# A change to a kernel

A Trainium2 kernel in raw Bass. Each change is traced through the code before it is run; then its result is given, and at the end why.

## The inputs

The reference program's inputs, by name, type and shape:

~~~text
L0_attn_x: float32 [2, 1024, 128]
L0_attn_w_qkv: float32 [384, 128]
L0_attn_w_out: float32 [128, 128]
L0_attn_b_out: float32 [128]
L0_ffn_Wg: float32 [128, 8]
L0_ffn_w1: float32 [128, 512]
L0_ffn_w2: float32 [512, 128]
L1_attn_in_proj_w: float32 [512, 128]
L1_attn_in_proj_b: float32 [512]
L1_attn_conv_w: float32 [256, 1, 4]
L1_attn_conv_b: float32 [256]
L1_attn_x_proj_w: float32 [40, 256]
L1_attn_dt_proj_w: float32 [256, 8]
L1_attn_dt_proj_b: float32 [256]
L1_attn_A_log: float32 [256, 16]
L1_attn_D_param: float32 [256]
L1_attn_out_proj_w: float32 [128, 256]
L1_attn_out_proj_b: float32 [128]
L1_ffn_w_up: float32 [512, 128]
L1_ffn_w_down: float32 [128, 512]
~~~

## The kernel

This version passes the check below. Parts that the changes do not touch are left out, as marked.

~~~python
from contextlib import ExitStack
import concourse.bass as bass
from concourse import mybir
F32 = mybir.dt.float32
BF16 = mybir.dt.bfloat16
ALU = mybir.AluOpType
ACT = mybir.ActivationFunctionType
AX = mybir.AxisListType
P = 128
CH = 512
TPC = CH // P
LN_EPS = 1e-5
# ... lines 13 to 15 left out
def macaron_kernel(nc, x_in, w_qkvT, w_outT, b_out, Wg, w1, w2, in_wT, in_b, conv_w, conv_b,
                   xp_wT, dt_wT, dt_b, A_log, D_param, op_wT, op_b, upT, downT, out):
    B, L, D = x_in.shape
    T = B * L
    NT = T // P
    NC = T // CH
    TPB = L // P
    E = Wg.shape[1]
    DFF = w1.shape[1]
    KB = DFF // P
    H, HD, WIN = 16, 8, 64
    JG = 4
    HPG = H // JG
# ... lines 29 to 36 left out
    with ExitStack() as ctx:
# ... lines 38 to 41 left out
        x = sb("x", [P, NT * D])
# ... lines 43 to 45 left out
        wg = sb("wg", [P, E])
# ... lines 47 to 49 left out
        wdn = sb("wdn", [P, KB, P])
# ... lines 51 to 60 left out
        ident = sb("ident", [P, P])
# ... lines 62 to 79 left out
        xnT = sb("xnT", [P, 2 * CH])
        xn, xT = xnT[:, 0:CH], xnT[:, CH:2 * CH]
# ... lines 82 to 93 left out
        hT = home(0, KB, CH)
        hsq = home(2048, KB, CH)
        aw = home(4096, DFF)
        ssum = home(7104, CH)
        top = sb("top", [P, TPC, 8])
# ... lines 99 to 120 left out
        ssub = g[:, 0, :].rearrange("p (j n) -> p j n", j=JG)
        pT = g[:, 1, :].rearrange("p (j n) -> p j n", j=JG)
# ... lines 123 to 132 left out
        bk01 = ctx.enter_context(nc.psum_tensor("bk01", [P, 1024], F32))
        bk2345 = ctx.enter_context(nc.psum_tensor("bk2345", [P, 2048], F32))
        bk23, bk45 = bk2345[:, 0:1024], bk2345[:, 1024:2048]
        bank = [bk01[:, 0:512], bk01[:, 512:1024], bk23[:, 0:512], bk23[:, 512:1024]]
        bk67 = ctx.enter_context(nc.psum_tensor("bk67", [P, 1024], F32))
        psT, bank5 = bk45[:, 0:512], bk45[:, 512:1024]
        psG, psQ = bk67[:, 0:512], bk67[:, 512:1024]
        psD = [psQ, bank5]
# ... lines 141 to 152 left out
        def layer_norm_semaphores(name, ternary=False):
            return {
# ... lines 155 to 158 left out
                "xn": sem(name + "_xn"),
                "xpose": sem(name + "_xpose"),
            }
        class Ffn:
            def __init__(self, name, ternary, w_up, w_down, func):
                self.ternary, self.w_up, self.w_down, self.func = ternary, w_up, w_down, func
                self.ln = layer_norm_semaphores(name, ternary)
                self.xn, self.xpose = self.ln["xn"], self.ln["xpose"]
                self.xT = sem(name + "_xT")
                self.up = sem(name + "_up")
                self.h = sem(name + "_h")
                self.gstep = sem(name + "_gstep")
                self.down = sem(name + "_down")
                self.xupd = sem(name + "_xupd")
# ... lines 173 to 179 left out
                else:
                    self.logit = sem(name + "_logit")
# ... lines 182 to 184 left out
        moe0 = Ffn("moe0", False, w1s, w2s, ACT.Relu)
        moe1 = Ffn("moe1", False, w1s, w2s, ACT.Relu)
        ter0 = Ffn("ter0", True, wup, wdn, ACT.Gelu)
        ter1 = Ffn("ter1", True, wup, wdn, ACT.Gelu)
        at = {k: sem("at_" + k) for k in (
            "full", "free", "qm", "bias", "s", "max", "sub", "p", "pt", "pts", "pv", "rden", "cx", "cxt", "cxs", "op", "xupd")} | layer_norm_semaphores("at")
        m1 = {k: sem("m1_" + k) for k in (
            "xT", "proj", "xb", "tap", "cstep", "conv", "u", "g")} | layer_norm_semaphores("m1")
        m2 = {k: sem("m2_" + k) for k in (
            "xp", "xdbc", "hi", "rest", "mid", "s3", "dt", "delta", "zc", "du0", "du", "B", "dBu", "dBup", "dA", "scan", "hC", "sum", "y", "yg", "op", "xupd", "bias", "hClast")}
# ... lines 195 to 221 left out
        def ln_apply(dve, r, idx, tok0, nt, ternary):
# ... lines 223 to 235 left out
            if not isinstance(idx, int) or idx > 0:
                dve.wait_ge(r["xpose"], idx)
            for i in range(nt):
                last = nc.vector.tensor_scalar(xn[:, i * D:(i + 1) * D], xs(tok0 + i * D, D), mv[:, i, 0:1],
                                               scale[:, i:i + 1], ALU.subtract, ALU.mult)
            last.then_inc(r["xn"], 1)
# ... lines 242 to 251 left out
        class Norm:
            def __init__(self, r, ternary, ready, before):
                self.r, self.ternary, self.ready, self.before = r, ternary, ready, before
            def first(self, dve, c):
                dve.wait_ge(*self.ready(c))
                ln_stats(dve, self.r, c, c * CH, TPC, self.ternary)
            def second(self, dve, c):
                if c == 0 and self.before:
                    dve.wait_ge(*self.before)
                ln_apply(dve, self.r, c, c * CH, TPC, self.ternary)
            def root(self, pool, c):
                ln_pool(pool, self.r, c, TPC, self.ternary)
        n_moe0 = Norm(moe0.ln, False, lambda c: (x_inp[c], 16), None)
        n_at = Norm(at, False, lambda c: (moe0.xupd, c + 1), (moe0.xpose, NC))
        n_moe1 = Norm(moe1.ln, False, lambda c: (at["xupd"], TPC * (c + 1)), (at["xpose"], NC))
        n_ter0 = Norm(ter0.ln, True, lambda c: (moe1.xupd, c + 1), (moe1.xpose, NC))
        n_m1 = Norm(m1, False, lambda c: (ter0.xupd, c + 1), (ter0.xpose, NC))
        n_ter1 = Norm(ter1.ln, True, lambda c: (m2["xupd"], c * CH // L + 1), (m1["xpose"], NC))
        def lead(dve, n):
            n.first(dve, 0)
            n.second(dve, 0)
            n.first(dve, 1)
        def advance(dve, n, following, c):
            if c + 1 < NC:
                n.second(dve, c + 1)
            elif following:
                following.second(dve, 0)
            if c + 2 < NC:
                n.first(dve, c + 2)
            elif following:
                following.first(dve, c + 2 - NC)
        def advance_two(dve, n, following, c):
            if c == 0:
                n.second(dve, 1)
                n.first(dve, 2)
            if c + 2 < NC:
                n.second(dve, c + 2)
            elif following:
                following.second(dve, c + 2 - NC)
            if c + 3 < NC:
# ... lines 292 to 298 stand in the diff
                if f is moe0 and c == 2:
                    thresholds(dve)
                carry_wait_vector()
                for i in range(TPC):
                    last = nc.vector.max(top[:, i, :], psG[:, i * 8:(i + 1) * 8])
                link(last)
                nc.vector.tensor_tensor(topd[:, :, :], top[:, :, :], top[:, :, 0:1].to_broadcast([P, TPC, 8]),
                                        ALU.subtract).then_inc(f.topd, 1)
                dve.wait_ge(f.tope, c + 1)
                link(nc.vector.tensor_reduce(gz[:, 0, :], tope[:, :, :], AX.X, ALU.add))
                link(nc.vector.reciprocal(gz[:, 1, :], gz[:, 0, :]))
                link(nc.vector.tensor_tensor(g12[:, :, :], tope[:, :, 0:2],
                                             gz[:, 1, :].rearrange("p (i o) -> p i o", o=1).to_broadcast([P, TPC, 2]),
                                             ALU.mult))
                link(nc.vector.tensor_tensor(gz[:, 2, :], g12[:, :, 0], g12[:, :, 1], ALU.add))
                link(nc.vector.tensor_scalar(gz[:, 3, :], gz[:, 2, :], F32_EPS, 2.0, ALU.max, ALU.mult))
                link(nc.vector.reciprocal(gz[:, 4, :], gz[:, 3, :]))
                link(nc.vector.tensor_tensor(gn[:, :, :], g12[:, :, :],
                                             gz[:, 4, :].rearrange("p (i o) -> p i o", o=1).to_broadcast([P, TPC, 2]),
                                             ALU.mult))
                nc.vector.tensor_tensor(gs[:, :], gn[:, :, 0], gn[:, :, 1], ALU.add).then_inc(f.scale, 1)
            def mean_square(c):
                dve.wait_ge(f.ssq, c + 1)
                nc.vector.tensor_scalar(gz[:, 0, :], psG[:, 0:TPC], 1.0 / DFF, None, ALU.mult).then_inc(f.gsum, 1)
            def rms(c):
                link = stepper(dve, f.gstep, c * 2)
                dve.wait_ge(f.rms, c + 1)
                link(nc.vector.tensor_scalar(gz[:, 2, :], gz[:, 1, :], RMS_EPS, 2.0, ALU.add, ALU.mult))
                link(nc.vector.reciprocal(gs[:, :], gz[:, 2, :]))
            def update(c):
                dve.wait_ge(f.down, c + 1)
                if not f.ternary:
                    dve.wait_ge(f.scale, c + 1)
                for i in range(TPC):
                    at_ = c * CH + i * D
                    last = nc.vector.scalar_tensor_tensor(out=xs(at_, D), in0=psD[c % 2][:, i * D:(i + 1) * D],
                                                          scalar=gs[:, i:i + 1], in1=xs(at_, D),
                                                          op0=ALU.mult, op1=ALU.add)
                last.then_inc(f.xupd, 1)
            for c in range(NC):
                if f.ternary:
                    advance_two(dve, n, following, c)
                    mean_square(c)
# ... lines 342 to 347 stand in the diff
                update(c)
                if f is moe0 and c == 0:
                    magnitudes(dve)
                if f is moe0 and c >= 2:
                    ternary_weights(dve, c - 2)
        def ffn_pool(pool, f, c):
            for k in range(0, KB, 2):
                pool.wait_ge(f.hsq, c * KB + k + 2)
                nc.gpsimd.tensor_tensor(hsq[:, k, :], hsq[:, k, :], hsq[:, k + 1, :], ALU.add).then_inc(f.sq, 1)
            pool.wait_ge(f.sq, 2 * c + 2)
            if c > 0:
                pool.wait_ge(f.ssq, c)
            nc.gpsimd.tensor_tensor(ssum[:, :], hsq[:, 0, :], hsq[:, 2, :], ALU.add).then_inc(f.ssum, 1)
        def ffn_root(pool, f, c):
            pool.wait_ge(f.gsum, c + 1)
            nc.gpsimd.tensor_tensor(gz[:, 1, :], gz[:, 0, :], half[:, 0:TPC], ALU.pow).then_inc(f.rms, 1)
        def transposes(pe, r, xT_s, idx, before=None):
            pe.wait_ge(r["xn"], idx + 1)
            if idx > 0:
                pe.wait_ge(xT_s, idx)
            elif before:
                pe.wait_ge(*before)
# ... lines 370 to 376 stand in the diff
                    if c > 0:
                        pe.wait_ge(f.topd, c)
                    elif psG_free:
                        pe.wait_ge(*psG_free)
                    if f is moe0 and c == 2:
                        pe.wait_ge(set_dve_step, 1)
                        nc.tensor.matmul(psG[:, 64:66], ones[:, :], asum[:, :], start=True, stop=True)
                    for i in range(TPC):
# ... lines 385 to 404 stand in the diff
                if c > 0:
                    pe.wait_ge(f.gsum, c)
                elif psG_free:
                    pe.wait_ge(*psG_free)
                for i in range(TPC):
                    last = nc.tensor.matmul(psG[:, i:i + 1], ssum[:, i * P:(i + 1) * P], ones[:, 0:1],
                                            start=True, stop=True)
# ... lines 412 to 417 stand in the diff
                    transposes(pe, f.ln, f.xT, c + 1)
                elif following:
                    following(pe)
                down(c)
            if ahead:
                ahead(pe)
            if f.ternary:
                token_sums(NC - 1)
        def copy_xT(act, r, xT_s, idx, used):
            act.wait_ge(r["xpose"], idx + 1)
# ... lines 428 to 440 stand in the diff
                    for k in range(KB):
                        act.wait_ge(f.h, c * KB + k + 1)
                        nc.scalar.activation(hsq[:, k, :], hT[:, k, :], ACT.Square).then_inc(f.hsq, 1)
                if c + 1 < NC:
                    copy_xT(act, f.ln, f.xT, c + 1, (f.up, (c + 1) * KB))
                elif following:
                    following(act)
                if not f.ternary:
                    act.wait_ge(f.topd, c + 1)
                    nc.scalar.activation(tope[:, :, :], topd[:, :, :], ACT.Exp).then_inc(f.tope, 1)
        psO = bk67[:, 0:H * (HD + 1)].rearrange("p (h e) -> p h e", e=HD + 1)
        psP, psX = bk67[:, 160:160 + P], bk67[:, 288:288 + P]
        psPT = [psT, bank5]
        def attn_bias(pool, c):
            pool.wait_ge(w_in, 16 * len(loads))
            pool.wait_ge(at["xn"], c + 1)
            chunk = x[:, c * CH:(c + 1) * CH].rearrange("p (t d) -> p t d", d=D)
            nc.gpsimd.tensor_tensor(chunk, chunk, bo[:, :].rearrange("p (o d) -> p o d", o=1).to_broadcast([P, TPC, D]),
                                    ALU.add).then_inc(at["bias"], 1)
        def attn_queries(pool, c):
            pool.wait_ge(at["free"], 5 * c + 2)
            for a in range(HPG):
                last = nc.gpsimd.tensor_tensor(qm[:, a, c * CH:(c + 1) * CH], qraw[:, :],
                                               qmask[:, a:a + 1].to_broadcast([P, CH]), ALU.mult)
            last.then_inc(at["qm"], 1)
        def attn_vector(dve):
            def soften(t, j):
                s3d = bank[j][:, :].rearrange("p (a k) -> p a k", a=HPG)
                if j == 0:
                    dve.wait_ge(at["s"], t + 1)
                nc.vector.tensor_reduce(smax[:, j * HPG:(j + 1) * HPG], s3d, AX.X, ALU.max).then_inc(at["max"], 1)
                dve.wait_ge(at["max"], t * JG + j + 1)
                m = smax[:, j * HPG:(j + 1) * HPG].rearrange("p (a o) -> p a o", o=1).to_broadcast([P, HPG, P])
                if t > 0:
                    dve.wait_ge(at["pt"], t * JG - JG + j + 1)
                nc.vector.tensor_tensor(ssub[:, j, :].rearrange("p (a k) -> p a k", a=HPG), s3d, m,
                                        ALU.subtract).then_inc(at["sub"], 1)
            def context(t):
                dve.wait_ge(at["pv"], t * JG + JG)
                nc.vector.reciprocal(rden[:, :], psO[:, :, HD]).then_inc(at["rden"], 1)
                dve.wait_ge(at["rden"], t + 1)
                if t > 0:
                    dve.wait_ge(at["cxt"], t)
                nc.vector.tensor_tensor(cx[:, :, :], psO[:, :, 0:HD],
                                        rden[:, :].rearrange("p (h o) -> p h o", o=1).to_broadcast([P, H, HD]),
                                        ALU.mult).then_inc(at["cx"], 1)
            def update(t):
                dve.wait_ge(at["op"], t + 1)
                dve.wait_ge(at["bias"], t // TPC + 1)
                nc.vector.tensor_tensor(xs(t * D, D), psP, xs(t * D, D), ALU.add).then_inc(at["xupd"], 1)
            for t in range(NT):
                c, i = t // TPC, t % TPC
                soften(t, 0)
                soften(t, 1)
                if t > 0:
                    context(t - 1)
                soften(t, 2)
                soften(t, 3)
                if t > 0:
                    update(t - 1)
                if i == 0 and c + 1 < NC:
                    n_at.second(dve, c + 1)
                if i == TPC - 1 and c + 2 < NC:
                    n_at.first(dve, c + 2)
                if t == 2:
                    scan_weights(dve)
                if t == NT - 3:
                    n_moe1.first(dve, 0)
                if t == NT - 2:
# ... lines 510 to 515 stand in the diff
            pe.wait_ge(at["xn"], 1)
            pe.wait_ge(moe0.xT, NC)
            for i in range(TPC):
                last = nc.tensor.transpose(psT[:, i * P:(i + 1) * P], xn[:, i * P:(i + 1) * P], ident[:, :])
            last.then_inc(at["xpose"], 1)
        def take_first(act):
            act.wait_ge(set_attn, 1)
            act.wait_ge(at["xpose"], 1)
            nc.scalar.copy(xw[:, 0, 64:64 + CH], psT).then_inc(at["free"], 1)
        def attn_tensor(pe):
            def transpose_x(c):
                pe.wait_ge(at["xn"], c + 1)
                pe.wait_ge(at["free"], 5 * c)
                for i in range(TPC):
                    last = nc.tensor.transpose(psQ[:, i * P:(i + 1) * P], xn[:, i * P:(i + 1) * P], ident[:, :])
                last.then_inc(at["xpose"], 1)
            def project_q(c):
                pe.wait_ge(at["free"], 5 * c + 1)
                nc.tensor.matmul(psQ, wqkv[:, 0:P], xw[:, c % 2, 64:64 + CH], start=True, stop=True
                                 ).then_inc(at["full"], 1)
            def project_k(c):
                pe.wait_ge(at["free"], 5 * c + 2)
                nc.tensor.matmul(psQ, wqkv[:, P:2 * P], xw[:, c % 2, 64:64 + CH], start=True, stop=True
                                 ).then_inc(at["full"], 1)
            def project_v(c, p):
                pe.wait_ge(at["free"], 5 * c + 3 + p)
                for n in range(4):
                    at_ = (4 * p + n) * 64
                    last = nc.tensor.matmul(psQ[:, n * P:(n + 1) * P], xw[:, c % 2, at_:at_ + P], wqkv[:, 2 * P:3 * P],
                                            start=True, stop=True)
                last.then_inc(at["full"], 1)
            def mask_scores(t, j):
                if t > 0:
                    pe.wait_ge(at["sub"], t * JG - JG + j + 1)
                first = int(t % TPB == 0)
                nc.tensor.matmul(bank[j][:, :].rearrange("p (a k) -> p a k", a=HPG), identb[:, :],
                                 mask1[:, first:first + 1, :].to_broadcast([P, HPG, P]),
                                 start=True, stop=False, skip_group_check=True)
            def scores(t):
                c, b, r = t // TPC, t // TPB, t % TPB
                pe.wait_ge(at["free"], 5 * c + 3)
                if c > 0:
                    pe.wait_ge(at["qm"], c)
                for a in range(HPG):
                    for s in range(2):
                        for j in range(JG):
                            last = nc.tensor.matmul(bank[j][64 * s:64 * s + 64, a * P:(a + 1) * P],
                                                    qm[32 * j:32 * j + 32, a, t * P + 64 * s:t * P + 64 * s + 64],
                                                    kT[32 * j:32 * j + 32, b, r * P + 64 * s:r * P + 64 * s + P],
                                                    start=False, stop=True, skip_group_check=True)
                last.then_inc(at["s"], 1)
            def prob_t(t, j):
                pe.wait_ge(at["p"], t * JG + j + 1)
                if t * JG + j >= 2:
                    pe.wait_ge(at["pts"], t * JG + j - 1)
                for a in range(HPG):
                    last = nc.tensor.transpose(psPT[j % 2][:, a * P:(a + 1) * P], ssub[:, j, a * P:(a + 1) * P],
                                               ident[:, :])
                last.then_inc(at["pt"], 1)
            def values(t, j):
                pe.wait_ge(at["pts"], t * JG + j + 1)
                if j == 0:
                    c, i = t // TPC, t % TPC
                    pe.wait_ge(at["free"], 5 * c + 4 + i // 2)
                    if t > 0:
                        pe.wait_ge(at["xupd"], t)
                for a in range(HPG):
                    h = j * HPG + a
                    for s in range(2):
                        last = nc.tensor.matmul(psO[64 * s:64 * s + 64, h, :],
# ... lines 586 to 591 stand in the diff
            def project(t):
                pe.wait_ge(at["cxs"], t + 1)
                nc.tensor.matmul(psP, cxT[:, :], wo[:, :], start=True, stop=True).then_inc(at["op"], 1)
            pe.wait_ge(w_in, 16 * len(loads))
            pe.wait_ge(moe0.xupd, NC - 1)
            project_q(0)
            project_k(0)
            pe.wait_ge(set_attn, 1)
            for j in range(JG):
                mask_scores(0, j)
            scores(0)
            project_v(0, 0)
            project_v(0, 1)
            for t in range(NT):
                c, i = t // TPC, t % TPC
                ahead = c + 1 < NC
                if ahead and i == 1:
                    transpose_x(c + 1)
                if ahead and i == 2:
                    project_k(c + 1)
                if ahead and i == 3:
                    project_v(c + 1, 1)
                prob_t(t, 0)
                if t > 0:
                    context_t(t - 1)
                prob_t(t, 1)
                if t > 0:
                    project(t - 1)
# ... lines 620 to 625 stand in the diff
                if ahead and i == 2:
                    project_v(c + 1, 0)
                if t + 1 < NT:
# ... lines 629 to 643 stand in the diff
                    act.wait_ge(at["free"], 5 * c - 4)
                    nc.scalar.copy(xw[:, c % 2, 0:64], xw[:, 1 - c % 2, CH:CH + 64])
                act.wait_ge(at["xpose"], c + 1)
                nc.scalar.copy(xw[:, c % 2, 64:64 + CH], psQ).then_inc(at["free"], 1)
            def take_q(c):
                act.wait_ge(at["full"], 4 * c + 1)
                if c == 0:
                    for a in range(HPG):
                        last = nc.scalar.activation(qm[:, a, 0:CH], psQ, ACT.Copy, scale=qmask[:, a:a + 1])
                    last.then_inc(at["free"], 1)
                    return
                if c > 1:
                    act.wait_ge(at["qm"], c - 1)
                nc.scalar.copy(qraw[:, :], psQ).then_inc(at["free"], 1)
            def take_k(c):
                act.wait_ge(at["full"], 4 * c + 2)
                b, r = c // (NC // B), c % (NC // B)
                nc.scalar.copy(kT[:, b, 64 + r * CH:64 + (r + 1) * CH], psQ).then_inc(at["free"], 1)
            def take_v(c, p):
                act.wait_ge(at["full"], 4 * c + 3 + p)
                if c >= 2:
                    act.wait_ge(at["pv"], (c - 1) * TPC * JG)
                nc.scalar.copy(va[:, c % 2, 4 * p:4 * p + 4, :, 0:HD],
                               psQ.rearrange("p (w h e) -> p w h e", w=4, e=HD)).then_inc(at["free"], 1)
            def probs(t, j):
                act.wait_ge(at["sub"], t * JG + j + 1)
                nc.scalar.activation(ssub[:, j, :], ssub[:, j, :], ACT.Exp).then_inc(at["p"], 1)
            def probs_t(t, j):
                act.wait_ge(at["pt"], t * JG + j + 1)
                if t > 0:
                    act.wait_ge(at["pv"], t * JG - JG + j + 1)
                nc.scalar.copy(pT[:, j, :], psPT[j % 2]).then_inc(at["pts"], 1)
            def copy_ctx(t):
                act.wait_ge(at["cxt"], t + 1)
                if t > 0:
                    act.wait_ge(at["op"], t)
                nc.scalar.copy(cxT[:, :], psX).then_inc(at["cxs"], 1)
            take_q(0)
            take_k(0)
            take_v(0, 0)
            take_v(0, 1)
# ... lines 685 to 690 stand in the diff
                probs(t, 1)
                probs_t(t, 0)
                if ahead and i == 1:
                    take_x(c + 1)
                if ahead and i == 2:
                    take_k(c + 1)
                if ahead and i == 3:
                    take_v(c + 1, 1)
                if t > 0:
                    copy_ctx(t - 1)
                probs(t, 2)
                probs_t(t, 1)
                probs(t, 3)
                probs_t(t, 2)
                if ahead and i == 1:
                    take_q(c + 1)
                if ahead and i == 2:
                    take_v(c + 1, 0)
# ... lines 709 to 716 stand in the diff
        xp_of = [bk67, bk01]
        def conv_chunk(dve, c, r):
            link = stepper(dve, m1["cstep"], c * (DC - 2))
            dve.wait_ge(m1["tap"], c + 1)
            acc = cacc[c % 2]
            for k in range(1, DC):
                for h in range(HV):
                    last = nc.vector.scalar_tensor_tensor(out=acc[:, h, :], in0=xb[:, r, h, k:k + CH],
                                                          scalar=cw[:, h, k:k + 1], in1=acc[:, h, :],
                                                          op0=ALU.mult, op1=ALU.add)
                if k < DC - 1:
                    link(last)
            last.then_inc(m1["conv"], 1)
        def ssm1_first(dve):
            conv_chunk(dve, 0, 0)
            n_m1.second(dve, 2)
        def ssm1_vector(dve):
            n_m1.first(dve, 3)
            conv_chunk(dve, 1, 1)
            n_m1.second(dve, 3)
            for c in range(2, NC):
                conv_chunk(dve, c, c % CPB)
        def in_proj(pe, c):
            pe.wait_ge(m1["xT"], c + 1)
            if c == 0:
                pe.wait_ge(ter0.h, NC * KB)
            for k in range(PROJ):
                if c > 0 and k < HV:
                    pe.wait_ge(m1["xb"], (c - 1) * HV + k + 1)
                if c > 0 and k >= HV:
                    pe.wait_ge(m1["g"], (c - 1) * HV + k - HV + 1)
                nc.tensor.matmul(bank[k][:, :], win[:, k * P:(k + 1) * P], xT[:, :],
# ... lines 749 to 759 left out
        def ssm1_tensor(pe):
            for c in range(NC):
                if c > 0:
                    in_proj(pe, c)
                if c + 1 < NC:
                    transposes(pe, m1, m1["xT"], c + 1)
                if c + 2 == NC:
                    x_proj(pe, 0, 0)
        def take_conv_in(act, c):
            r = c % CPB
            if r > 0:
                act.wait_ge(m1["xb"], c * HV)
                for h in range(HV):
                    nc.scalar.copy(xb[:, r, h, 0:DC - 1], xb[:, r - 1, h, CH:CH + DC - 1])
            for h in range(HV):
# ... lines 775 to 777 left out
                nc.scalar.activation(xb[:, r, h, DC - 1:], bank[h][:, :], ACT.Identity,
# ... lines 779 to 787 left out
        def take_gate(act, c):
            for h in range(HV):
                act.wait_ge(m1["proj"], c * PROJ + HV + h + 1)
                nc.scalar.activation(g[:, h, bass.ds(c * CH, CH)], bank[HV + h][:, :], ACT.Silu,
# ... lines 792 to 797 left out
        def ssm1_scalar(act):
            nc.scalar.preload_act_table(ACT.Silu)
            for c in range(NC):
                take_conv_in(act, c)
                take_tap(act, c)
                if c + 1 < NC:
                    copy_xT(act, m1, m1["xT"], c + 1, (m1["proj"], (c + 1) * PROJ))
# ... lines 805 to 812 left out
        def ssm2_vector(dve):
# ... lines 814 to 851 left out
            def out_add(b):
                dve.wait_ge(m2["op"], b + 1)
                dve.wait_ge(m2["bias"], b + 1)
                nc.vector.tensor_tensor(xs(b * L, L), dA[b][:, :], xs(b * L, L), ALU.add).then_inc(m2["xupd"], 1)
            out_add(0)
            n_ter1.first(dve, 0)
# ... lines 858 to 861 left out
            n_ter1.second(dve, 0)
            n_ter1.first(dve, 1)
            out_add(1)
        def ssm2_pool(pool):
# ... lines 866 to 877 left out
            def gate(i):
                b, h = UNITS[i]
                pool.wait_ge(m2["y"], i + 1)
                nc.gpsimd.tensor_tensor(g[:, h, b * L:(b + 1) * L], ysb[:, :], g[:, h, b * L:(b + 1) * L], ALU.mult
                                        ).then_inc(m2["yg"], 1)
# ... lines 883 to 893 left out
            for k in range(STEPS):
# ... lines 895 to 909 left out
                if i > 0 and n == 6:
                    gate(i - 1)
                if i < len(UNITS) - 1 and n == 12:
                    delta_u(i + 1)
        def ssm2_tensor(pe):
            def dt_proj(i):
                b, h = UNITS[i]
                pe.wait_ge(m2["xdbc"], b + 1)
                if i == 0:
                    pe.wait_ge(m1["xT"], NC)
                elif i == 1:
# ... lines 921 to 929 left out
            def take_off(b, n, part):
                pe.wait_ge(part, b + 1)
                for r in range(CPB):
                    last = nc.tensor.matmul(xp_of[b][0:n, r * CH:(r + 1) * CH], minusb[0:n, 0:n],
                                            s3[b][0:n, r * CH:(r + 1) * CH], start=False, stop=True,
                                            skip_group_check=True)
# ... lines 936 to 942 left out
            def spread_B(k):
# ... lines 944 to 950 left out
                elif k == 8 or k == 12:
# ... lines 952 to 957 left out
            def add_skip(i, r):
                b, h = UNITS[i]
                nc.tensor.matmul(bk01[:, r * CH:(r + 1) * CH], diagD[:, h, :],
                                 u[:, h, b * L + r * CH:b * L + (r + 1) * CH],
                                 start=False, stop=False, skip_group_check=True)
            def add_state(k):
# ... lines 964 to 969 left out
                elif k % NS == 0:
                    pe.wait_ge(m2["y"], k // NS)
                for r in range(CPB):
                    last = nc.tensor.matmul(bk01[:, r * CH:(r + 1) * CH], ident[:, :], hC[k % 4][:, r * CH:(r + 1) * CH],
                                            start=(k % NS == 0), stop=(k % NS == NS - 1), skip_group_check=True)
# ... lines 975 to 994 left out
            def out_proj(b):
                pe.wait_ge(m2["scan"], STEPS - 1 + b)
                pe.wait_ge(m2["yg"], (b + 1) * HV)
                for t in range(TPB):
                    for h in range(HV):
                        last = nc.tensor.matmul(dA[b][:, t * P:(t + 1) * P],
                                                g[:, h, b * L + t * P:b * L + (t + 1) * P], wop[:, h, :],
                                                start=(t % TPC == 0 and h == 0), stop=(h == HV - 1),
                                                skip_group_check=True)
# ... lines 1004 to 1009 left out
        def ssm2_scalar(act):
            def take_xdbc(b):
                act.wait_ge(m2["xp"], b + 1)
                act.wait_ge(set_xdbc, 1)
                nc.scalar.copy(xdbc[b][0:KS3 + RK, :], xp_of[b][0:KS3 + RK, :]).then_inc(m2["xdbc"], 1)
            def take_hi(b):
                nc.scalar.copy(s3[b][:, :], xp_of[b][0:KS3, :]).then_inc(m2["hi"], 1)
            def take_mid(b):
                act.wait_ge(m2["rest"], 2 * b + 1)
                nc.scalar.copy(s3[b][0:4 * NS, :], xp_of[b][0:4 * NS, :]).then_inc(m2["mid"], 1)
            def take_lo(b):
                act.wait_ge(m2["rest"], 2 * b + 2)
                nc.scalar.copy(s3[b][0:2 * NS, :], xp_of[b][0:2 * NS, :]).then_inc(m2["s3"], 1)
            def take_z(i):
                act.wait_ge(m2["dt"], i + 1)
                nc.scalar.copy(delta[:, i, :], z_of[i][:, :]).then_inc(m2["zc"], 1)
# ... lines 1026 to 1033 left out
            def take_sum(i):
# ... lines 1035 to 1040 left out
                nc.scalar.copy(ysb[:, :], bk01[:, :]).then_inc(m2["y"], 1)
            def decay(k):
# ... lines 1043 to 1047 left out
                elif k == 1:
# ... lines 1049 to 1086 left out
        def thresholds(dve):
            link = stepper(dve, set_dve_step, 1)
            nc.vector.tensor_scalar(thr[:, 0:2], psG[:, 64:66], 0.5 / (DFF * D), None, ALU.mult)
            link(nc.vector.tensor_scalar(thr[:, 2:4], psG[:, 64:66], -0.5 / (DFF * D), None, ALU.mult))
# ... lines 1091 to 1097 left out
        def scan_weights(dve):
            dve.wait_ge(set_act, 1)
            nc.vector.tensor_scalar(aneg[:, :], aneg[:, :], -1.0, None, ALU.mult)
            for h in range(HV):
                last = nc.vector.tensor_scalar(diagD[:, h, :], ident[:, :], dpar[:, h:h + 1], None, ALU.mult)
            last.then_inc(set_dve, 1)
        first_loads = [
            (wg[:, :], Wg), (w1s[:, :], w1), (w2s[:, :, :], w2.rearrange("(k p) n -> p k n", p=P)),
# ... lines 1106 to 1122 left out
        def _(sp):
# ... lines 1124 to 1153 left out
            for c in range(NC):
                sp.wait_ge(ter1.xupd, c + 1)
# ... lines 1156 to 1159 left out
        def _(pool):
# ... lines 1161 to 1169 left out
            link(nc.gpsimd.memset(ident[:, :], 0.0))
            select(ident[:, :], ALU.not_equal, 1.0, 0, [[-1, P]], 1)
# ... lines 1172 to 1177 left out
            for j in range(JG):
                select(qmask[32 * j:32 * j + 32, :], ALU.is_ge, 0.0, 0, [[-HD, HPG]], 1)
            for j in range(JG):
# ... lines 1181 to 1207 left out
            for c in range(NC):
                n_moe1.root(pool, c)
            nc.gpsimd.memset(xb[:, 0, :, 0:DC - 1], 0.0).then_inc(set_front, 1)
            for c in range(2):
                n_ter0.root(pool, c)
            n_ter0.root(pool, 2)
            pool.wait_ge(moe1.down, NC)
            nc.gpsimd.memset(xdbc[1][:, :], 1.0).then_inc(set_xdbc, 1)
            for c in range(NC):
                ffn_pool(pool, ter0, c)
                if c + 3 < NC:
                    n_ter0.root(pool, c + 3)
                else:
                    n_m1.root(pool, c + 3 - NC)
                ffn_root(pool, ter0, c)
            n_m1.root(pool, NC - 1)
            pool.wait_ge(w_in, 16 * len(loads))
            pool.wait_ge(m1["xn"], NC)
            ssm2_pool(pool)
            for c in range(3):
                n_ter1.root(pool, c)
            for c in range(NC):
                ffn_pool(pool, ter1, c)
                if c + 3 < NC:
                    n_ter1.root(pool, c + 3)
                ffn_root(pool, ter1, c)
        @block.scalar
        def _(act):
            for dst, src in first_loads:
                act.dma_start(dst, src).then_inc(w_moe, 16)
            act.preload_act_table(ACT.Exp)
# ... lines 1239 to 1245 stand in the diff
            ssm1_scalar(act)
            ssm2_scalar(act)
            copy_xT(act, ter1.ln, ter1.xT, 0, (m2["delta"], len(UNITS)))
            ffn_scalar(act, ter1, None)
        @block.vector
        def _(dve):
            dve.wait_ge(set_pool, 1)
# ... lines 1253 to 1259 stand in the diff
            ffn_vector(dve, ter1, n_ter1, None)
        @block.tensor
        def _(pe):
            pe.wait_ge(w_moe, 16 * len(first_loads))
            pe.wait_ge(set_pool, 1)
# ... lines 1265 to 1271 stand in the diff
            pe.wait_ge(set_ssm, 1)
            ssm1_tensor(pe)
            pe.wait_ge(set_dve, 1)
            ssm2_tensor(pe)
            transposes(pe, ter1.ln, ter1.xT, 0)
            ffn_tensor(pe, ter1, None, (m2["xupd"], B), lambda c: (m2["xupd"], B))
def kernel(**inputs):
    import numpy as _np
    import concourse.bacc as _bacc
    from concourse import mybir as _mybir
    from concourse.bass_utils import run_bass_kernel_spmd as _run
    def turned(name):
        return _np.ascontiguousarray(_np.asarray(inputs[name]).T)
    def plain(name):
        return _np.ascontiguousarray(inputs[name])
    def columns(name):
        return _np.ascontiguousarray(_np.asarray(inputs[name]).reshape(-1, P).T)
    conv = plain("L1_attn_conv_w")
    ins = [
        ("x", plain("L0_attn_x")), ("w_qkvT", turned("L0_attn_w_qkv")), ("w_outT", turned("L0_attn_w_out")),
        ("b_out", plain("L0_attn_b_out")), ("Wg", plain("L0_ffn_Wg")), ("w1", plain("L0_ffn_w1")),
        ("w2", plain("L0_ffn_w2")), ("in_wT", turned("L1_attn_in_proj_w")), ("in_b", columns("L1_attn_in_proj_b")),
        ("conv_w", conv.reshape(conv.shape[0], conv.shape[2])), ("conv_b", columns("L1_attn_conv_b")),
        ("xp_wT", turned("L1_attn_x_proj_w")), ("dt_wT", turned("L1_attn_dt_proj_w")),
        ("dt_b", plain("L1_attn_dt_proj_b")), ("A_log", plain("L1_attn_A_log")), ("D_param", columns("L1_attn_D_param")),
        ("op_wT", turned("L1_attn_out_proj_w")), ("op_b", plain("L1_attn_out_proj_b")),
        ("upT", turned("L1_ffn_w_up")), ("downT", turned("L1_ffn_w_down")),
    ]
    nc = _bacc.Bacc("TRN2", target_bir_lowering=False, num_devices=1)
    arrays = {f"in_{n}_dram": a for n, a in ins}
# ... lines 1302 to 1308 left out
~~~

## The check

Each version is built for the chip and then run in the instruction-level simulator with its race detector on. The run must end, and the outputs must be finite and agree with the reference within bounds. A version can fail by a data race, a semaphore race, a deadlock, NaN or inf, wrong values, a read of memory that it has not written, or a refusal by the build. The simulator fills memory that was never written with NaN and refuses most reads of bytes that still belong to an earlier tile.

## Change 1, to the kernel above

~~~diff
--- before.py
+++ after.py
@@ -292,7 +292,7 @@
                 n.first(dve, c + 3)
             elif following:
                 following.first(dve, c + 3 - NC)
-        def ffn_vector(dve, f, n, following, between=None):
+        def ffn_vector(dve, f, n, following, between=None, begun=False):
             def gate(c):
                 link = stepper(dve, f.gstep, c * 8)
                 dve.wait_ge(f.logit, c + 1)
@@ -342,6 +342,9 @@
                     if between and c == NC - 1:
                         between(dve)
                     rms(c)
+                elif begun and c == 0:
+                    n.first(dve, 2)
+                    gate(c)
                 else:
                     advance(dve, n, following, c)
                     gate(c)
@@ -370,7 +373,17 @@
             for i in range(TPC):
                 last = nc.tensor.transpose(psT[:, i * P:(i + 1) * P], xn[:, i * P:(i + 1) * P], ident[:, :])
             last.then_inc(r["xpose"], 1)
-        def ffn_tensor(pe, f, following, psG_free, psD_free, ahead=None):
+        def up_block(pe, f, k):
+            nc.tensor.matmul(bank[k][:, :], f.w_up[:, k * P:(k + 1) * P], xT[:, :],
+                             start=True, stop=True).then_inc(f.up, 1)
+        def down_block(pe, f, c, k):
+            pe.wait_ge(f.h, c * KB + k + 1)
+            for i in range(TPC):
+                last = nc.tensor.matmul(psD[c % 2][:, i * P:(i + 1) * P], hT[:, k, i * P:(i + 1) * P],
+                                        f.w_down[:, k, :], start=(k == 0 and i == 0), stop=(k == KB - 1),
+                                        skip_group_check=True)
+            return last
+        def ffn_tensor(pe, f, following, psG_free, psD_free, ahead=None, begun=False):
             def up(c):
                 pe.wait_ge(f.xT, c + 1)
                 if not f.ternary:
@@ -385,20 +398,17 @@
                         last = nc.tensor.matmul(psG[:, i * 8:(i + 1) * 8], xT[:, i * P:(i + 1) * P], wg[:, :],
                                                 start=True, stop=True)
                     last.then_inc(f.logit, 1)
+                if begun and c == 0:
+                    return
                 for k in range(KB):
-                    nc.tensor.matmul(bank[k][:, :], f.w_up[:, k * P:(k + 1) * P], xT[:, :],
-                                     start=True, stop=True).then_inc(f.up, 1)
+                    up_block(pe, f, k)
             def down(c):
                 if c > 1:
                     pe.wait_ge(f.xupd, c - 1)
                 elif psD_free:
                     pe.wait_ge(*psD_free(c))
                 for k in range(KB):
-                    pe.wait_ge(f.h, c * KB + k + 1)
-                    for i in range(TPC):
-                        last = nc.tensor.matmul(psD[c % 2][:, i * P:(i + 1) * P], hT[:, k, i * P:(i + 1) * P],
-                                                f.w_down[:, k, :], start=(k == 0 and i == 0), stop=(k == KB - 1),
-                                                skip_group_check=True)
+                    last = down_block(pe, f, c, k)
                 last.then_inc(f.down, 1)
             def token_sums(c):
                 pe.wait_ge(f.ssum, c + 1)
@@ -412,6 +422,8 @@
                 last.then_inc(f.ssq, 1)
             for c in range(NC):
                 up(c)
+                if begun and c == 0:
+                    continue
                 if f.ternary and c > 0:
                     token_sums(c - 1)
                 if c + 1 < NC:
@@ -428,13 +440,15 @@
             if used:
                 act.wait_ge(*used)
             nc.scalar.copy(xT[:, :], psT).then_inc(xT_s, 1)
-        def ffn_scalar(act, f, following):
+        def take_up(act, f, c, k):
+            act.wait_ge(f.up, c * KB + k + 1)
+            nc.scalar.activation(hT[:, k, :], bank[k][:, :], f.func).then_inc(f.h, 1)
+        def ffn_scalar(act, f, following, begun=False):
             if f.ternary:
                 nc.scalar.preload_act_table(f.func)
             for c in range(NC):
-                for k in range(KB):
-                    act.wait_ge(f.up, c * KB + k + 1)
-                    nc.scalar.activation(hT[:, k, :], bank[k][:, :], f.func).then_inc(f.h, 1)
+                for k in range(0 if c > 0 or not begun else KB, KB):
+                    take_up(act, f, c, k)
                 if f.ternary:
                     if c > 0:
                         act.wait_ge(f.ssum, c)
@@ -510,6 +524,7 @@
                     n_moe1.second(dve, 0)
                 if t == NT - 1:
                     n_moe1.first(dve, 1)
+                    n_moe1.second(dve, 1)
             context(NT - 1)
             update(NT - 1)
         def transpose_first(pe):
@@ -586,6 +601,16 @@
                                                 pT[:, j, a * P + 64 * s:a * P + 64 * s + 64],
                                                 va[:, t // TPC % 2, 2 * (t % TPC) + s, h, :], start=True, stop=True)
                 last.then_inc(at["pv"], 1)
+            def expert_transposes():
+                pe.wait_ge(moe1.xn, 1)
+                pe.wait_ge(at["free"], 5 * NC)
+                for i in range(TPC):
+                    last = nc.tensor.transpose(psQ[:, i * P:(i + 1) * P], xn[:, i * P:(i + 1) * P], ident[:, :])
+                last.then_inc(moe1.xpose, 1)
+            def expert_up(k):
+                pe.wait_ge(moe1.xT, 1)
+                pe.wait_ge(at["sub"], NT * JG - JG + k + 1)
+                up_block(pe, moe1, k)
             def context_t(t):
                 pe.wait_ge(at["cx"], t + 1)
                 nc.tensor.transpose(psX, cx[:, :, :].rearrange("p h e -> p (h e)"), ident[:, :]).then_inc(at["cxt"], 1)
@@ -620,6 +645,8 @@
                 if t + 1 < NT:
                     mask_scores(t + 1, 0)
                     mask_scores(t + 1, 1)
+                if t == NT - 1:
+                    expert_up(0)
                 prob_t(t, 2)
                 if ahead and i == 1:
                     project_q(c + 1)
@@ -629,15 +656,26 @@
                     mask_scores(t + 1, 2)
                     mask_scores(t + 1, 3)
                     scores(t + 1)
+                if t == NT - 2:
+                    expert_transposes()
+                if t == NT - 1:
+                    expert_up(1)
                 values(t, 0)
                 values(t, 1)
                 prob_t(t, 3)
+                if t == NT - 1:
+                    expert_up(2)
                 values(t, 2)
                 values(t, 3)
-                if t == NT - 1:
-                    transposes(pe, moe1.ln, moe1.xT, 0, (at["pts"], NT * JG - 1))
+            expert_up(3)
+            pe.wait_ge(at["pts"], NT * JG - 1)
+            transposes(pe, moe1.ln, moe1.xT, 1)
+            down_block(pe, moe1, 0, 0)
+            down_block(pe, moe1, 0, 1)
             context_t(NT - 1)
+            down_block(pe, moe1, 0, 2)
             project(NT - 1)
+            down_block(pe, moe1, 0, 3).then_inc(moe1.down, 1)
         def attn_scalar(act):
             def take_x(c):
                 if c % (NC // B) > 0:
@@ -685,6 +723,10 @@
             for t in range(NT):
                 c, i = t // TPC, t % TPC
                 ahead = c + 1 < NC
+                if t == NT - 1:
+                    act.wait_ge(moe1.xpose, 1)
+                    act.wait_ge(moe0.up, NC * KB)
+                    nc.scalar.copy(xT[:, :], psQ).then_inc(moe1.xT, 1)
                 if t > 0:
                     probs_t(t - 1, 3)
                 probs(t, 0)
@@ -709,8 +751,11 @@
                 if t == 0:
                     act.wait_ge(w_in, 16 * len(loads))
                     nc.scalar.activation(aneg[:, :], alog[:, :], ACT.Exp).then_inc(set_act, 1)
+            take_up(act, moe1, 0, 0)
+            take_up(act, moe1, 0, 1)
             probs_t(NT - 1, 3)
-            copy_xT(act, moe1.ln, moe1.xT, 0, (moe0.up, NC * KB))
+            take_up(act, moe1, 0, 2)
+            take_up(act, moe1, 0, 3)
             copy_ctx(NT - 1)
         CPB = L // CH
         PROJ = 2 * HV
@@ -1239,7 +1284,7 @@
             copy_xT(act, moe0.ln, moe0.xT, 0, None)
             ffn_scalar(act, moe0, take_first)
             attn_scalar(act)
-            ffn_scalar(act, moe1, lambda act: copy_xT(act, ter0.ln, ter0.xT, 0, (moe1.up, NC * KB)))
+            ffn_scalar(act, moe1, lambda act: copy_xT(act, ter0.ln, ter0.xT, 0, (moe1.up, NC * KB)), begun=True)
             ffn_scalar(act, ter0, lambda act: copy_xT(act, m1, m1["xT"], 0, (ter0.up, NC * KB)))
             act.wait_ge(set_ssm, 1)
             act.wait_ge(set_front, 1)
@@ -1253,7 +1298,7 @@
             lead(dve, n_moe0)
             ffn_vector(dve, moe0, n_moe0, n_at)
             attn_vector(dve)
-            ffn_vector(dve, moe1, n_moe1, n_ter0)
+            ffn_vector(dve, moe1, n_moe1, n_ter0, begun=True)
             ffn_vector(dve, ter0, n_ter0, n_m1, ssm1_first)
             ssm1_vector(dve)
             ssm2_vector(dve)
@@ -1265,7 +1310,8 @@
             transposes(pe, moe0.ln, moe0.xT, 0)
             ffn_tensor(pe, moe0, transpose_first, None, None)
             attn_tensor(pe)
-            ffn_tensor(pe, moe1, lambda pe: transposes(pe, ter0.ln, ter0.xT, 0, (moe1.xT, NC)), (at["xupd"], NT), None)
+            ffn_tensor(pe, moe1, lambda pe: transposes(pe, ter0.ln, ter0.xT, 0, (moe1.xT, NC)), (at["xupd"], NT), None,
+                       begun=True)
             pe.wait_ge(set_dve_step, 8)
             ffn_tensor(pe, ter0, lambda pe: transposes(pe, m1, m1["xT"], 0, (ter0.xT, NC)), (moe1.topd, NC),
                        lambda c: (moe1.xupd, c + 3), lambda pe: in_proj(pe, 0))
~~~

### Trace

1. Hunks in order.
 - `ffn_vector`: `begun` makes trip c=0 run only `n.first(dve, 2)` and `gate(0)`.
 - `ffn_tensor`: `up_block` (bank[k], xT, `f.up`) and `down_block` (psD, hT, `f.h`) are split out. With `begun`, `up(0)` returns after the router matmuls, and trip 0 then does `continue`.
 - `ffn_scalar`: `take_up` is split out. With `begun`, its c=0 loop is empty.
 - `attn_vector`: `n_moe1.second(dve, 1)` is added at t=NT-1 (xn, `moe1.xn`).
 - `attn_tensor`: `expert_transposes` (psQ, `moe1.xpose`), `expert_up(0..3)` (banks 0-3, `moe1.up`), `transposes(..., 1)` (psT) and four `down_block` calls (psQ, `moe1.down`).
 - `attn_scalar`: an early copy of psQ to xT (`moe1.xT`), and four `take_up` calls (hT, `moe1.h`). The old `copy_xT(..., 0, ...)` is removed.
 - The three moe1 calls pass `begun=True`.

2. Sizes. TPC = 512/128 = 4. `bank` has four entries indexed by k, so KB = 4 is taken here. The shapes suggest NC = 4 and NT = 16, used below as sample values. psQ is bank 7; psO, psP, psX and psG lie in bank 6; psT is bank 4; the other probability buffer is bank5.

3. Is psQ free for `expert_transposes` at t=14? It waits `at["free"]` for 5*NC = 20. Each chunk yields five increments: take_x (for chunk 0 `take_first`), take_q, take_k and two of take_v. The last, `take_v(3, 1)`, is at t=11. Twenty therefore means that every ScalarE read of psQ has finished. The line `pe.wait_ge(at["free"], 5 * NC)` closes this.

4. Can that transpose deadlock? It waits `moe1.xn` for 1, which DVE raises at the end of its t=14 trip, after `update(13)`. That update needs `project(13)`, which PE issues earlier in t=14, and `copy_ctx(13)`, earlier in ACT's t=14. `soften(14, 3)` needs only `scores(14)` and the transposes of t=13. Nothing DVE needs sits behind the PE wait. ACT at t=15 waits `moe1.xpose` 1 before `probs_t(14, 3)`. PE's `values(14, 0)` needs pts 57, and `values(14, 1)` needs pts 58, both given in ACT's t=14. No cycle.

5. Early xT copy: the last earlier readers of xT are the moe0 router and up matmuls. In moe0 the router matmuls precede the up matmuls, so `act.wait_ge(moe0.up, NC * KB)` covers both; the Trainium skill's TensorE page says MATMULs start and complete in program order. `moe1.xT` becomes 1.

6. `expert_up(k)` overwrites bank[k] with start=True. For k=0 it waits `at["sub"]` 64-4+1 = 61, for k=3 it waits 64. `soften(15, k)` gives exactly those counts after its subtraction, the last read of the bank; its reduction is fenced by `at["max"]`. The score matmuls of t=15 are complete by then, since DVE waited for `at["s"]` 16. Closed.

7. `take_up(0..3)` writes hT[k] from bank[k] after `moe1.up` k+1. `home` and several attention buffers are on left-out lines, so whether hT shares bytes with anything `values(15, j)` still reads cannot be settled here, and nothing is built on it.

8. Down blocks: psQ is written with start on k=0, i=0 after `moe1.h` 1. ACT copied psQ to xT before that `take_up` on its FIFO queue, and `expert_up(0)` waited for that copy's `moe1.xT` completion, so psQ's reader is done. The interleaved `context_t(15)` and `project(15)` write bank 6 and leave bank 7's accumulation bits alone. `moe1.down` rises once for chunk 0, as before.

9. Chunk 1 norm: `second(dve, 1)` waits `moe1.xpose` 1, given at PE's t=14, and then rewrites xn. `transposes(pe, moe1.ln, moe1.xT, 1)` waits xn 2 and xT 1; psT's last reader is `probs_t(15, 2)`, pts 63 = NT*JG-1, which is waited for. DVE reaches `second(1)` after `update(14)`, which needs `project(14)`, earlier in PE's t=15. `moe1.xpose` is then 2. DVE's `begun` branch skips the second `second(1)` and keeps `first(2)`; trip 1 goes on with `second(2)`, which waits xpose 2. Counts agree.

10. `ffn_tensor` trip 0 with `begun`: `up(0)` waits `f.xT` 1, then `psG_free`, which is `at["xupd"]` 16, and issues `nc.tensor.matmul(psG[:, i * 8:(i + 1) * 8], xT[:, i * P:(i + 1) * P], wg[:, :], ...)`. It thus reads chunk 0 from xT after all four up blocks and all four down blocks. Before the change, the router matmuls stood ahead of the up matmuls in the same `up(c)`. Who rewrites xT next, and does that writer wait for this read?

11. The next writer is ACT in `ffn_scalar(moe1, begun=True)`. At c=0 its take_up range is `range(KB, KB)`, empty. moe1 is not ternary, so the next call is `copy_xT(act, f.ln, f.xT, 1, (f.up, 4))`. It waits `moe1.xpose` 2 and `moe1.up` 4, then runs `nc.scalar.copy(xT[:, :], psT)`.

12. Values: `moe1.up` is 4 once `expert_up(3)` completes. `moe1.xpose` is 2 once the early `transposes(..., 1)` completes. Both precede the router matmuls of chunk 0 on PE's queue. Neither count says anything about those later matmuls. In the old order up >= 4 implied that the router read was complete; moving the up blocks ahead took that meaning away.

13. Could another wait on ACT supply the order? Before this copy ACT runs `copy_ctx(15)`, which waits `at["cxt"]` 16, from `context_t(15)`. That also precedes `down_block(..., 3)`, `project(15)` and the router. ACT's wait for `f.topd`, the one tied to `f.logit`, comes after `copy_xT` in the loop body: `if not f.ternary: act.wait_ge(f.topd, c + 1)`. So no path leads from the router read to the copy.

14. Could the reverse order exist, router strictly after copy? `up(0)` waits only `moe1.xT` 1, already met by the early copy, and `at["xupd"]` 16. The latter runs through `copy_ctx(15)`, `project(15)` and DVE's `update(15)`, none of which waits for the ACT copy of chunk 1. The two accesses are unordered on every schedule. In time, ACT begins the copy right after `copy_ctx(15)`, while PE still has project, a down block and DVE's update to wait for, so the router probably even sees chunk 1's tokens and gates chunk 0 wrongly.

15. Remaining places. For c=1, `up(1)` waits xT 2 and topd 1, runs router before up blocks, and the copy of chunk 2 waits up 8, which again covers the router. bank[k] in `up(1)` follows `down_block`'s waits on `moe1.h` 1..4. hT for chunk 1 follows chunk 0's down matmuls by PE order. Both hold, so only trip 0 is broken.

16. Weighing: no deadlock appears, semaphore counts match, and operands are the kinds already used on these engines. The certain fault is the ACT write of xT (chunk 1) against the PE router reads of xT (chunk 0), with no semaphore between them. Wrong gates would be its consequence, but with the race detector on, the unordered pair should be reported first. Forecast: a data race on xT.

Verdict before the run: it fails with a data race (chance of passing: 4 in 100).

### Result

The version failed with a data race.

~~~text
RaceCondition: Single-core race (core 0)
READ(xnT) without proper synchronization with prior op WRITE(xnT) which is Activation instruction #203, but this READ is only synchronized with Activation instructions through #202.
Prior Instruction I-1241 : ACT TensorCopy wait:S[moe1_up]>=4 out=[dt.float32@xnT_set+512:[[1024, 128], [1, 512]]] in=[dt.float32@bk2345_set+1024:[[2048, 128], [1, 512]]]  update:S[moe1_xT]++1
Current Instruction I-5481 :  PE Matmult wait:S[at_xupd]>=16 out=[dt.float32@bk67_set:[[1024, 128], [1, 8]]] in=[dt.float32@wg_set:[[8, 128], [1, 8]], dt.float32@xnT_set+512:[[1024, 128], [1, 128]]] start_tensor_calc=True stop_tensor_calc=True tile_size=(128, 128) tile_position=(0, 0) 
~~~

## Trying a fix

Steps 10 to 13 found this fault. I-1241, Activation instruction #203, is the chunk 1 copy into `xnT` at offset 512 after `moe1_up>=4`; I-5481 is a chunk 0 router matmul after `at_xupd>=16`. The copy needs the count that follows the router: `moe1.logit` 1.

~~~diff
--- before.py
+++ after.py
@@ -457,4 +457,6 @@
                         nc.scalar.activation(hsq[:, k, :], hT[:, k, :], ACT.Square).then_inc(f.hsq, 1)
                 if c + 1 < NC:
+                    if begun and c == 0:
+                        act.wait_ge(f.logit, 1)
                     copy_xT(act, f.ln, f.xT, c + 1, (f.up, (c + 1) * KB))
                 elif following:
~~~

The last chunk 0 router matmul raises `moe1.logit`, so the copy now follows all four reads. No cycle appears: the router needs `update(NT - 1)`, whose `copy_ctx(NT - 1)` precedes the new wait on ScalarE. The second logit increment needs `moe1.xT` 2, hence this copy, so the count is safe. The remaining risk is a hidden conflict in the left-out placement of `hT`, but its early writes precede the reported race, so that risk looks small. Chance of passing: 88 in 100.

The patched version passed the check.

The run confirms that a wait for `moe1.logit` 1 before the chunk 1 copy is enough for this check; the patched version was not run on a chip. The patch cures the fault. It gives up the overlap of that copy with `project(NT - 1)`, the last down block, `update(NT - 1)` and the router. Issuing `transposes(pe, moe1.ln, moe1.xT, 1)` after `up(0)` would also order the pair, through `moe1.xpose` 2, but later on TensorE.

## Why change 1 failed

The deciding rule is the message's: a read must be synchronized with the write. Before the change the router stood ahead of the up blocks in `up(c)`. The Trainium skill's TensorE page says that MATMULs complete in program order, so the full up count also covered the router's read.

A chip would be exposed too, because the Trainium skill's overview page calls unsynchronized access to the same memory a real hazard. There the router could score chunk 1's tokens for chunk 0 (not run).

The trace in hindsight. The forecast of a data race on xT was right, and steps 10 to 13, which decided it, hold. One word of step 1 is too strong: with `begun`, trip c=0 of `ffn_vector` does not run only `n.first(dve, 2)` and `gate(0)`, since `update(c)` after the branches still runs.

The sample sizes of step 2 are borne out: `at_xupd>=16` gives NT = 16, and `moe1_up>=4` fits KB = 4. Step 7 left open, because of left-out lines, which bytes `home` shares. The patched version keeps those early `take_up` writes and passes, which settles that doubt for the simulator only. Step 14's guess that the router would probably see chunk 1's tokens was not tested by a run. No second fault showed.

To carry over. When part of a loop trip is hoisted ahead, check every reader left behind against each semaphore that used to cover it by program order: here the `f.up` count stood for the router's read of xT only while the router was issued before the up blocks.
